# Final combine and output stage: finer loading of expert outputs, residual of images 2 and 3 added in PSUM, stores fed by two engines; later issue of the fp16 constants load

A Trainium2 kernel in raw Bass, reviewed for correctness before it was run.

## The reference

~~~python
import numpy as np
import jax
import jax.numpy as jnp
def _softmax(x, axis=-1):
    return jax.nn.softmax(x, axis=axis)
def _gelu(x):
    return jax.nn.gelu(x, approximate=True)
def _silu(x):
    return jax.nn.silu(x)
def _sigmoid(x):
    return jax.nn.sigmoid(x)
def _layernorm(x, axis=-1, eps=1e-05):
    m = jnp.mean(x, axis=axis, keepdims=True)
    v = jnp.var(x, axis=axis, keepdims=True)
    return (x - m) / jnp.sqrt(v + eps)
def _scatter_add(tgt, idx, src, axis=0):
    return tgt.at[idx].add(src)
def _segment_sum(src, seg, n):
    return jax.ops.segment_sum(src, seg, n)
kernel_name = 'mk_metaformer_d1_conv_nchw512_r4_4e329b'
def setup_inputs(seed: int=0):
    np.random.seed(seed)
    _w = jnp.asarray
    def _rec_inputs():
        import jax
        import jax.numpy as jnp
        _gk = jax.random.key(seed)
        x = -0.000125 + 0.9999 * jax.random.normal(jax.random.fold_in(_gk, 1), (4, 128, 32, 32), jnp.float32)
        return x
    x = _rec_inputs()
    def _L0_conv_setup():
        import jax, jax.numpy as jnp
        import numpy as np
        CH = 128
        CI = CH // 4
        DILS = (1, 4, 8, 12)
        GN_GROUPS = 32
        def conv2d(x, w, dil=1, pad=0):
            return jax.lax.conv_general_dilated(x, w, window_strides=(1, 1), padding=[(pad, pad), (pad, pad)], rhs_dilation=(dil, dil), dimension_numbers=('NCHW', 'OIHW', 'NCHW'))
        def group_norm(x, gamma, beta, groups=GN_GROUPS, eps=1e-05):
            N, C, H, W = x.shape
            xg = x.reshape(N, groups, C // groups, H, W)
            mu = jnp.mean(xg, axis=(2, 3, 4), keepdims=True)
            var = jnp.var(xg, axis=(2, 3, 4), keepdims=True)
            xn = ((xg - mu) * jax.lax.rsqrt(var + eps)).reshape(N, C, H, W)
            return xn * gamma[None, :, None, None] + beta[None, :, None, None]
        def dyn_branch(xd, w_cat, d):
            f = jax.nn.softmax(conv2d(xd, w_cat, dil=d, pad=d), axis=1)
            N, C, H, W = xd.shape
            xp = jnp.pad(xd, ((0, 0), (0, 0), (d, d), (d, d)))
            out = jnp.zeros_like(xd)
            k = 0
            for i in range(3):
                for j in range(3):
                    out = out + xp[:, :, i * d:i * d + H, j * d:j * d + W] * f[:, k:k + 1]
                    k += 1
            return out
        key = jax.random.key(seed)
        ks = jax.random.split(key, 16)
        s = 0.05
        return {'x': jax.random.normal(ks[0], (4, CH, 32, 32), jnp.float32), 'w_scale1': jax.random.normal(ks[1], (CI, CH, 1, 1), jnp.float32) * s, 'gn1_g': jnp.ones((CI,), jnp.float32), 'gn1_b': jnp.zeros((CI,), jnp.float32), 'w_cata': jax.random.normal(ks[2], (9, CI, 3, 3), jnp.float32) * s, 'w_catb': jax.random.normal(ks[3], (9, CI, 3, 3), jnp.float32) * s, 'w_catc': jax.random.normal(ks[4], (9, CI, 3, 3), jnp.float32) * s, 'w_catd': jax.random.normal(ks[5], (9, CI, 3, 3), jnp.float32) * s, 'w_scale2': jax.random.normal(ks[6], (CI, 5 * CI, 1, 1), jnp.float32) * s, 'gn2_g': jnp.ones((CI,), jnp.float32), 'gn2_b': jnp.zeros((CI,), jnp.float32), 'w_scale3': jax.random.normal(ks[7], (CH, CI, 1, 1), jnp.float32) * s, 'gn3_g': jnp.ones((CH,), jnp.float32), 'gn3_b': jnp.zeros((CH,), jnp.float32)}
    _L0_conv_all = _L0_conv_setup()
    _L0_conv_in = {k: v for k, v in _L0_conv_all.items() if k in ('w_scale1', 'gn1_g', 'gn1_b', 'w_cata', 'w_catb', 'w_catc', 'w_catd', 'w_scale2', 'gn2_g', 'gn2_b', 'w_scale3', 'gn3_g', 'gn3_b')}
    del _L0_conv_all
    def _L0_ffn_setup():
        import jax, jax.numpy as jnp
        import numpy as np
        B, S, D = (8, 512, 128)
        E, K, H = (8, 2, 512)
        key = jax.random.key(seed)
        ks = jax.random.split(key, 6)
        scale = 0.02
        return {'x': jax.random.normal(ks[0], (B, S, D), dtype=jnp.float32), 'gate_w': jax.random.normal(ks[1], (E, D), dtype=jnp.float32) * scale, 'w1': jax.random.normal(ks[2], (E, H, D), dtype=jnp.float32) * scale, 'b1': jax.random.normal(ks[3], (E, H), dtype=jnp.float32) * scale, 'w2': jax.random.normal(ks[4], (E, D, H), dtype=jnp.float32) * scale, 'b2': jax.random.normal(ks[5], (E, D), dtype=jnp.float32) * scale}
    _L0_ffn_all = _L0_ffn_setup()
    _L0_ffn_in = {k: v for k, v in _L0_ffn_all.items() if k in ('gate_w', 'w1', 'b1', 'w2', 'b2')}
    del _L0_ffn_all
    return {'x': x, 'L0_conv_w_scale1': _L0_conv_in['w_scale1'], 'L0_conv_gn1_g': _L0_conv_in['gn1_g'], 'L0_conv_gn1_b': _L0_conv_in['gn1_b'], 'L0_conv_w_cata': _L0_conv_in['w_cata'], 'L0_conv_w_catb': _L0_conv_in['w_catb'], 'L0_conv_w_catc': _L0_conv_in['w_catc'], 'L0_conv_w_catd': _L0_conv_in['w_catd'], 'L0_conv_w_scale2': _L0_conv_in['w_scale2'], 'L0_conv_gn2_g': _L0_conv_in['gn2_g'], 'L0_conv_gn2_b': _L0_conv_in['gn2_b'], 'L0_conv_w_scale3': _L0_conv_in['w_scale3'], 'L0_conv_gn3_g': _L0_conv_in['gn3_g'], 'L0_conv_gn3_b': _L0_conv_in['gn3_b'], 'L0_ffn_gate_w': _L0_ffn_in['gate_w'], 'L0_ffn_w1': _L0_ffn_in['w1'], 'L0_ffn_b1': _L0_ffn_in['b1'], 'L0_ffn_w2': _L0_ffn_in['w2'], 'L0_ffn_b2': _L0_ffn_in['b2']}
def reference(x, L0_conv_w_scale1, L0_conv_gn1_g, L0_conv_gn1_b, L0_conv_w_cata, L0_conv_w_catb, L0_conv_w_catc, L0_conv_w_catd, L0_conv_w_scale2, L0_conv_gn2_g, L0_conv_gn2_b, L0_conv_w_scale3, L0_conv_gn3_g, L0_conv_gn3_b, L0_ffn_gate_w, L0_ffn_w1, L0_ffn_b1, L0_ffn_w2, L0_ffn_b2):
    import jax
    import jax.numpy as jnp
    def _L0_conv_ref(x, w_scale1, gn1_g, gn1_b, w_cata, w_catb, w_catc, w_catd, w_scale2, gn2_g, gn2_b, w_scale3, gn3_g, gn3_b):
        import jax, jax.numpy as jnp
        import numpy as np
        CH = 128
        CI = CH // 4
        DILS = (1, 4, 8, 12)
        GN_GROUPS = 32
        def conv2d(x, w, dil=1, pad=0):
            return jax.lax.conv_general_dilated(x, w, window_strides=(1, 1), padding=[(pad, pad), (pad, pad)], rhs_dilation=(dil, dil), dimension_numbers=('NCHW', 'OIHW', 'NCHW'))
        def group_norm(x, gamma, beta, groups=GN_GROUPS, eps=1e-05):
            N, C, H, W = x.shape
            xg = x.reshape(N, groups, C // groups, H, W)
            mu = jnp.mean(xg, axis=(2, 3, 4), keepdims=True)
            var = jnp.var(xg, axis=(2, 3, 4), keepdims=True)
            xn = ((xg - mu) * jax.lax.rsqrt(var + eps)).reshape(N, C, H, W)
            return xn * gamma[None, :, None, None] + beta[None, :, None, None]
        def dyn_branch(xd, w_cat, d):
            f = jax.nn.softmax(conv2d(xd, w_cat, dil=d, pad=d), axis=1)
            N, C, H, W = xd.shape
            xp = jnp.pad(xd, ((0, 0), (0, 0), (d, d), (d, d)))
            out = jnp.zeros_like(xd)
            k = 0
            for i in range(3):
                for j in range(3):
                    out = out + xp[:, :, i * d:i * d + H, j * d:j * d + W] * f[:, k:k + 1]
                    k += 1
            return out
        xd = jax.nn.relu(group_norm(conv2d(x, w_scale1), gn1_g, gn1_b))
        outs = [dyn_branch(xd, w, d) for w, d in zip((w_cata, w_catb, w_catc, w_catd), DILS)]
        cat = jnp.concatenate([xd] + outs, axis=1)
        y = jax.nn.relu(group_norm(conv2d(cat, w_scale2), gn2_g, gn2_b))
        y = jax.nn.relu(group_norm(conv2d(y, w_scale3), gn3_g, gn3_b))
        return y
    def _L0_ffn_ref(x, gate_w, w1, b1, w2, b2):
        import jax, jax.numpy as jnp
        import numpy as np
        B, S, D = (8, 512, 128)
        E, K, H = (8, 2, 512)
        batch, seq, dim = x.shape
        x_flat = x.reshape(-1, dim)
        T = x_flat.shape[0]
        gate_logits = x_flat @ gate_w.T
        topk_vals, topk_idx = jax.lax.top_k(gate_logits, K)
        topk_w = jax.nn.softmax(topk_vals, axis=-1)
        comb = jnp.zeros((T, E), dtype=x_flat.dtype)
        comb = comb.at[jnp.arange(T)[:, None], topk_idx].add(topk_w)
        out = jnp.zeros_like(x_flat)
        for e in range(E):
            h = jax.nn.gelu(x_flat @ w1[e].T + b1[e], approximate=False)
            y = h @ w2[e].T + b2[e]
            out = out + comb[:, e:e + 1] * y
        return out.reshape(batch, seq, dim)
    def _gn(v, G=32, eps=1e-05):
        B_, C_, H_, W_ = v.shape
        g = v.reshape(B_, G, C_ // G, H_, W_)
        m = jnp.mean(g, axis=(2, 3, 4), keepdims=True)
        s = jnp.var(g, axis=(2, 3, 4), keepdims=True)
        return ((g - m) / jnp.sqrt(s + eps)).reshape(v.shape)
    def _ln_c(v, eps=1e-06):
        m = jnp.mean(v, axis=1, keepdims=True)
        s = jnp.var(v, axis=1, keepdims=True)
        return (v - m) / jnp.sqrt(s + eps)
    def _ln_t(v, eps=1e-05):
        m = jnp.mean(v, axis=-1, keepdims=True)
        s = jnp.var(v, axis=-1, keepdims=True)
        return (v - m) / jnp.sqrt(s + eps)
    def _to_tokens(v):
        B_, C_, H_, W_ = v.shape
        return v.reshape(B_, C_, H_ * W_).transpose(0, 2, 1)
    def _from_tokens(t, like):
        B_, C_, H_, W_ = like.shape
        return t.transpose(0, 2, 1).reshape(B_, C_, H_, W_)
    x = x + _L0_conv_ref(_ln_c(x), L0_conv_w_scale1, L0_conv_gn1_g, L0_conv_gn1_b, L0_conv_w_cata, L0_conv_w_catb, L0_conv_w_catc, L0_conv_w_catd, L0_conv_w_scale2, L0_conv_gn2_g, L0_conv_gn2_b, L0_conv_w_scale3, L0_conv_gn3_g, L0_conv_gn3_b)
    t = _to_tokens(x)
    t = t + _L0_ffn_ref(_ln_t(t), L0_ffn_gate_w, L0_ffn_w1, L0_ffn_b1, L0_ffn_w2, L0_ffn_b2)
    x = _from_tokens(t, x)
    return x
_drawn_inputs = setup_inputs
def setup_inputs(seed=0):
    import zlib
    import numpy as np
    out = dict(_drawn_inputs(seed))
    spreads = {'L0_conv_gn1_g': (1.0, 0.2),
     'L0_conv_gn1_b': (0.0, 0.1),
     'L0_conv_gn2_g': (1.0, 0.2),
     'L0_conv_gn2_b': (0.0, 0.1),
     'L0_conv_gn3_g': (1.0, 0.2),
     'L0_conv_gn3_b': (0.0, 0.1)}
    factors = {'L0_ffn_b1': 8.0, 'L0_ffn_b2': 4.854}
    for name, (base, spread) in spreads.items():
        noise = np.random.default_rng([zlib.crc32(name.encode()), seed]).standard_normal(out[name].shape)
        drawn = base * np.exp(spread * noise) if base else spread * noise
        out[name] = jnp.asarray(drawn.astype(out[name].dtype))
    for name, factor in factors.items():
        out[name] = (out[name] * factor).astype(out[name].dtype)
    return out
~~~

## The kernel before

This version passed the check below.

Parts that the change does not touch are left out, as marked.

~~~python
from contextlib import ExitStack
import concourse.bass as bass
import numpy as np
from concourse import mybir
from concourse.alu_op_type import AluOpType as ALU
ACT = mybir.ActivationFunctionType
F32 = mybir.dt.float32
F16 = mybir.dt.float16
I32 = mybir.dt.int32
U32 = mybir.dt.uint32
AX_X = mybir.AxisListType.X
P = 128
B, C, HH, WW = 4, 128, 32, 32
HW = HH * WW
T = B * HW
CI = 32
KK = 9
DILS = (1, 4, 8, 12)
ND = len(DILS)
PAD = max(DILS)
WP = HH + 2 * PAD
HALF = HW // 2
RH = HH // 2
PT = HW // P
TT = T // P
E, HID = 8, 512
HC = HID // P
NQ = 2 * TT
STEP = 2 * P
NJ = (2 * T + E * (STEP - 1)) // STEP
HT = TT // 2
KA = -(-(T - E * (STEP - 1)) // STEP)
QA = KA * STEP // P
LN_C_EPS, GN_EPS, LN_T_EPS = 1e-6, 1e-5, 1e-5
SX = 2.0 ** 7
SW = 2.0 ** 8
SF = 2.0 ** 12
COLS = {}
# ... lines 39 to 46 left out
NS = _cols()
WX = {"w1": (0, HID), "w2": (HID, 2 * HID), "b1": (2 * HID, 2 * HID + HC), "b2": (2 * HID + HC, 2 * HID + HC + 1)}
NWX = WX["b2"][1]
# ... lines 50 to 81 left out
def build(nc, x, small, c16, experts, out):
    ctx = ExitStack()
    with ctx:
        def sb(name, shape, dt=F32):
            return ctx.enter_context(nc.sbuf_tensor(name, shape, dt))
        def sem(name):
            return ctx.enter_context(nc.semaphore(name))
        X = sb("X", [P, T])
        prm = sb("prm", [P, NS])
        k16 = sb("k16", [P, NC16], F16)
        SCR = sb("SCR", [P, 2 * TT * C + STEP])
        RG = sb("RG", [P, P + E])
        WC1 = sb("WC1", [P, CI])
        WCS = sb("WCS", [P, 2, KK * ND * KK], F16)
        WCB = sb("WCB", [P, KK, ND, P // 2], F16)
        W2B = sb("W2B", [P, 5, P])
        MV = sb("MV", [P, 4, HW])
        MSQ, VAR, LOG = MV[:, 0, :], MV[:, 1, :], MV[:, 2:4, :]
        Z = sb("Z", [P, HW])
        RX = sb("RX", [P, 2 * WP * WP])
        XD = RX[:, 0:WP * WP].rearrange("p (h w) -> p h w", w=WP)
        XP = [RX[:, (2 + i) * WP * WP // 2:(3 + i) * WP * WP // 2].bitcast(F16).rearrange("p (h w) -> p h w", w=WP)
              for i in range(2)]
        HI = [slice(0, P // 2), slice(P // 2, P)]
        LO = HI[::-1]
        XTL = RX[:, 0:TT * (C + E)].rearrange("p (t n) -> p t n", t=TT)
        st = sb("st", [P, 2, 6])
        aff = sb("aff", [P, 16])
        FE = sb("FE", [P, 2, PT * B * KK])
        mx = sb("mx", [P, ND, PT * B])
        FHL = sb("FHL", [P, ND, PT * B * KK, 2], F16)
        FT = sb("FT", [P, ND, HW], F16)
        PRF = sb("PRF", [P, 8 * HW + STEP])
        PR = PRF[:, 0:8 * HW].rearrange("p (a n) -> p a n", a=8)
        DIRECT = MV[:, 0:2, :]
        SUM1, SUM2, RING, OWN = PR[:, 0:2, :], PR[:, 2:4, :], PR[:, 4:7, :], PR[:, 7, :]
        R3 = PR[:, 0:4, :]
        NROW = C
        XN = SCR[:, TT * C:TT * C + TT * NROW].rearrange("p (t n) -> p t n", n=NROW)
        XSQ = PR[:, 0:T // HW, :].rearrange("p a n -> p (a n)")
# ... lines 122 to 124 left out
        TOKEN_BANK = (5, 2, 3)
        OHN, RUN = 16, 4
        NRUN = OHN // RUN
        OHR = sb("OHR", [P, 2 * TT * P], F16)[:, :].rearrange("p (m i r n) -> p m i r n", i=NRUN, r=P, n=RUN)
        QB = NQ - QA
        ohq_at = KA * STEP
        ohq_to = ohq_at + 3 * TT * QB
        OHQ_B = PRF[:, ohq_at:ohq_to].bitcast(F16).rearrange("p (m v i q n) -> p m v i q n", v=3, i=NRUN, q=QB, n=RUN)
        OHQ_A = PRF[:, ohq_to:ohq_to + 3 * TT // 2 * QA].bitcast(F16).rearrange(
            "p (m v i q n) -> p m v i q n", v=3, i=NRUN, q=QA, n=RUN)
        WIDE = RX[:, TT * (C + E):2 * WP * WP].bitcast(F16)
        IOTA_R = WIDE[:, 0:P * RUN].rearrange("p (r n) -> p r n", n=RUN)
        YIN = SCR[:, 0:2 * TT * C].rearrange("p (t j c) -> p t j c", j=2, c=C)
        CMB = PR[:, 0:2, :].rearrange("p s (i n) -> p s i n", n=C)
        OUT = PR[:, 2:4, :]
# ... lines 140 to 153 left out
        NL = NJ - KA
# ... lines 155 to 161 left out
        NR = 8
        NWE = 4
        GX = RX[:, 0:NR * C].rearrange("p (r n) -> p r n", r=NR)
        YS = RX[:, NR * C:2 * NR * C].rearrange("p (r n) -> p r n", r=NR)
        WE = sb("WE", [P, NWE, NWX])
        XTA, YTA = SCR, PRF
        GF = MV[:, 2:4, :]
        GY = MV[:, 0, :].rearrange("p (s n) -> p s n", n=C)
        PS = ctx.enter_context(nc.psum_tensor("PS", [P, 8, 512], F32))
        xr = nc.dram_tensor("token_rows", [T, NROW], F32).ap()
        xra = nc.dram_tensor("first_token_rows", [T // 2, NROW], F32).ap()
        yr = nc.dram_tensor("expert_rows", [2 * T, C], F32).ap()
        def prm_(name):
            a, b = COLS[name]
            return prm[:, a:b]
        def k16_(name):
            a, b = C16[name]
            return k16[:, a:b]
        def bank(i, n=512):
            return PS[:, i, 0:n]
        def banks2(i):
# ... lines 183 to 220 left out
        gsub_done, gexp_done = sem("gsub_done"), sem("gexp_done")
        mask_done, rank_done = sem("mask_done"), sem("rank_done")
        scatter_ready = sem("scatter_ready")
        zeros_done, si_done = sem("zeros_done"), sem("si_done")
        qr_done, ohr_done, ohq_done = sem("qr_done"), sem("ohr_done"), sem("ohq_done")
        dest_done, steps_done, pad_done = sem("dest_done"), sem("steps_done"), sem("pad_done")
        first_steps_done = sem("first_steps_done")
        gather_ready = sem("gather_ready")
        g_in = [sem(f"g_in{j}") for j in range(8)]
        y_out = [sem(f"y_out{j}") for j in range(8)]
        xt_done, xtc_done, h_done, gelu_done = sem("xt_done"), sem("xtc_done"), sem("h_done"), sem("gelu_done")
        y_done, yt_done, to_done, ys_done = sem("y_done"), sem("yt_done"), sem("to_done"), sem("ys_done")
        y_in = [sem(f"y_in{i}") for i in range(2 * B)]
        comb_done, ot_done, fin_done = sem("comb_done"), sem("ot_done"), sem("fin_done")
        gates_done, gated_done = sem("gates_done"), sem("gated_done")
        comb4_done = sem("comb4_done")
        dve_step, pool_step = sem("dve_step"), sem("pool_step")
        out_done = [sem(f"out_done{b}") for b in range(B)]
        pool_held = sem("pool_held")
        PLAN = ('SsDssEsss', 'SsDssEsss', 'SsDssEsss', 'SPsPsDsPE')
        NPR = ND * KK
        def of_kind(kinds, n):
            return sum(1 for m in range(n) if PLAN[m // KK][m % KK] in kinds)
        FB_BANK = (2, 3, 4)
        LOWER_FILTERS_BANK = 4
        ROWS_OF = ((0, RH + DILS[0]), (RH + DILS[0], HH))
# ... lines 247 to 250 left out
        TOP = 3
        SOFTMAX_STEPS = (0, 1, 2, 3, 4, 6)
        FILTERS_AT = 2 * TOP + 8
        LOGITS_AT = (8, 9, 9, 10, 11, 12, 12, 13, 14)
        FIRST_FILTERS_AFTER = 5
        ACCUMULATE = []
# ... lines 257 to 268 left out
        NPAIR = NQ // 2
        OLAG = 1
        FIRST_OUT = 4
        FIRST_SCATTERS = 2
        ONES_AT = {1: (0,), 2: (1, 2, 3)}
        ONE_HOTS_AT = {2: (0,), 3: (1, 2, 3)}
# ... lines 275 to 283 left out
        LAST_WRITE = [min(m for m in range(NJ + 1) if complete(m) >= STEP * (k + 1)) for k in range(NPAIR)]
        def turned_out_by(j):
            begun = (j + 8) // 2 if j < NPAIR - 3 else (NPAIR + 4) // 2 + 3 * (j - NPAIR + 4) // 2
            return min(begun, sum(1 for m in LAST_WRITE if m <= j - OLAG))
        def turned_by(j):
            if j < 0:
                return 1
            return min(NPAIR, j + 3) if j > KA - 3 else min(KA, j + 3)
        def part(j, name):
            a, b = WX[name]
            return WE[:, j % NWE, a:b]
        def first_layer(j, c):
            at = (c % 2) * STEP
            return PS[:, 2 + 2 * (j % 2) + c // 2, at:at + STEP]
        IN, OUT_T = PS[:, 0, 0:STEP], PS[:, 1, 0:STEP]
        def second_layer(j):
            return PS[:, 6 if j < KA else 6 + j % 2, 0:STEP]
        def column(engine, j):
            return nc.values_load(ati[0:1, 1, j:j + 1], engines=(engine,), min_val=0, max_val=2 * T - 1,
                                  skip_runtime_bounds_check_because="a step begins at a slot of its expert")
        def load_outputs(engine, b, h):
            t0 = b * PT + h * PT // 2
            engine.dma_start(YIN[:, t0:t0 + PT // 2, :, :].rearrange("p t c n -> p (t c n)"),
                             yr.rearrange("(p t) n -> p (t n)", t=2 * TT)[:, 2 * t0 * C:2 * (t0 + PT // 2) * C]
                             ).then_inc(y_in[2 * b + h], 16)
        block = ctx.enter_context(nc.Block())
        @block.sync
        def _(sp):
            sp.dma_start(prm[:, :], small).then_inc(small_in, 16)
            for b in (1, 3):
                sp.dma_start(X[:, b * HW:(b + 1) * HW], x[b]).then_inc(x_in[b], 16)
            def store_rows(b):
                sp.wait_ge(xn_done, PT * (b + 1))
                if b < B // 2:
                    sp.dma_start(xra.rearrange("(p t) n -> p t n", t=HT)[:, b * PT:(b + 1) * PT, :],
                                 XN[:, b * PT:(b + 1) * PT, :]).then_inc(first_rows_out[b], 16)
                sp.dma_start(xr.rearrange("(p t) n -> p t n", t=TT)[:, b * PT:(b + 1) * PT, :],
                             XN[:, b * PT:(b + 1) * PT, :]).then_inc(rows_out[b], 16)
            def take_expert(j):
                if j == KA:
                    sp.wait_ge(steps_done, 2)
                if j >= NWE:
                    sp.wait_ge(yt_done, j - NWE + 1)
                e = nc.values_load(ati[0:1, 0, j:j + 1], engines=(mybir.EngineType.SP,), min_val=0, max_val=E - 1,
                                   skip_runtime_bounds_check_because="a count of experts passed, or an expert's number")
                sp.dma_start(WE[:, j % NWE, :], experts[:, bass.ds(e, 1), :].rearrange("p e n -> p (e n)")
                             ).then_inc(w_in[j % NWE], 16)
            for b in range(B // 2):
                store_rows(b)
            sp.wait_ge(first_steps_done, 1)
            for j in range(NWE):
                take_expert(j)
            for b in range(B // 2, B):
                store_rows(b)
            for j in range(NWE, NJ):
                take_expert(j)
            for j in range(NR):
                sp.wait_ge(y_out[j], 16 * ((NQ - 1 - j) // NR + 1))
            for b in range(B):
                load_outputs(sp, b, 0)
            for b in range(B):
                for h in range(2):
                    sp.wait_ge(fin_done, 2 * b + h + 1)
                    sp.dma_start(out[b][:, h * HALF:(h + 1) * HALF],
                                 OUT[:, b % 2, h * HALF:(h + 1) * HALF]).then_inc(out_done[b], 16)
            for b in range(B):
                sp.wait_ge(out_done[b], 32)
        @block.gpsimd
        def _(pool):
            for t in (XD, XP[0], XP[1], WCB, W2B):
                ap = t[:, :, :] if len(t.shape) == 3 else t[:, :, :, :].rearrange("p a b c -> p a (b c)")
                nc.gpsimd.memset(ap, 0.0).then_inc(zero_done, 1)
            for d in range(ND):
                for n in range(d * KK, (d + 1) * KK):
                    if PLAN[d][n % KK] == "s":
                        pool.wait_ge(prod_done, 2 * n + 2)
                        if of_kind("s", n) > of_kind("s", d * KK):
                            pool.wait_ge(ring_used, of_kind("s", n))
                        nc.gpsimd.tensor_tensor(SUM2[:, d % 2, :], SUM2[:, d % 2, :], product_buffer(n),
                                                ALU.add).then_inc(ring_used, 1)
            steps = [0]
            def chain(ins):
                steps[0] += 1
                ins.then_inc(pool_step, 1)
                pool.wait_ge(pool_step, steps[0])
            def token_variance(b):
                s = slice(b * PT, (b + 1) * PT)
                me, ve, mo, vo = (st4[:, s, k] for k in (1, 2, 4, 5))
                pool.wait_ge(tstat_done, b + 1)
                chain(nc.gpsimd.tensor_tensor(ts[:, 0, s], me, mo, ALU.subtract))
                chain(nc.gpsimd.tensor_tensor(ts[:, 0, s], ts[:, 0, s], ts[:, 0, s], ALU.mult))
# ... lines 375 to 380 left out
                chain(nc.gpsimd.tensor_scalar(ts[:, 2, s], ts[:, 2, s], -0.5, None, ALU.mult))
                pool.wait_ge(tstd_done, b + 1)
                nc.gpsimd.tensor_tensor(nb[:, s], ts[:, 2, s], rN[:, s], ALU.mult).then_inc(taff_done, 1)
            pool.wait_ge(logit_done, ND)
            nc.gpsimd.tensor_copy(IOTA_R, k16_("iota").unsqueeze(2).to_broadcast([P, P, RUN])).then_inc(wide_done, 1)
            for b in range(B // 2):
                token_variance(b)
                s = slice((b + 2) * HW, (b + 3) * HW)
                pool.wait_ge(r3_done, 2 * (b + 3))
                nc.gpsimd.tensor_tensor(X[:, s], X[:, s], R3[:, b + 2, :], ALU.add).then_inc(x1_done[b + 2], 2)
            for b in range(B // 2):
                pool.wait_ge(first_rows_out[b], 16)
            def gather(q):
                if q >= NR and q % 2 == 0:
                    pool.wait_ge(xt_done, (q - NR) // 2 + 1)
                    pool.sem_inc(pool_held, 1)
                nc.gpsimd.indirect_dma_start(GX[:, q % NR, :], None, xra if q < QA else xr, bass.IndirectOffsetOnAxis(
                    ap=dsti[:, 0, q:q + 1].bitcast(U32), axis=0)).then_inc(g_in[q % NR], 16)
            def scatter(q):
                if q % 2 == 0:
                    pool.wait_ge(ys_done, q // 2 + 1)
                    pool.sem_inc(pool_held, 1)
                nc.gpsimd.indirect_dma_start(yr, bass.IndirectOffsetOnAxis(ap=dsti[:, 1, q:q + 1].bitcast(U32), axis=0),
                                             YS[:, q % NR, :], None).then_inc(y_out[q % NR], 16)
            pool.wait_ge(gather_ready, 1)
            pool.sem_inc(pool_held, 1)
            for q in range(QA):
                gather(q)
            for q in range(2 * FIRST_SCATTERS):
                scatter(q)
            for b in range(B):
                pool.wait_ge(rows_out[b], 16)
            pool.wait_ge(gather_ready, 2)
            pool.sem_inc(pool_held, 1)
            for q in range(QA, NQ):
                gather(q)
                if (q - QA) % 2 == 1:
                    scatter(2 * FIRST_SCATTERS + (q - QA) // 2)
            for q in range(2 * FIRST_SCATTERS + (NQ - QA) // 2, NQ):
                scatter(q)
            pool.wait_ge(gates_done, 2)
            for b in range(B):
                if b >= 2:
                    pool.wait_ge(ot_done, 2 * (b - 1))
                for h in range(2):
                    t, i = b * PT + (h + 1) * PT // 2 - 1, (h + 1) * PT // 2 - 1
                    pool.wait_ge(y_in[2 * b + h], 16)
                    chain(nc.gpsimd.tensor_scalar(CMB[:, b % 2, i, :], YIN[:, t, 1, :], gates[:, 1, t:t + 1], None, ALU.mult))
                    pool.wait_ge(gated_done, 2 * b + h + 1)
                    nc.gpsimd.tensor_tensor(CMB[:, b % 2, i, :], CMB[:, b % 2, i, :], GY[:, i, :], ALU.add).then_inc(comb4_done, 1)
        @block.scalar
        def _(act):
            steps = [0]
            def inverse_std(out_, var, done):
                steps[0] += 1
                nc.scalar.activation(out_, var, ACT.Ln).then_inc(ln_done, 1)
                act.wait_ge(ln_done, steps[0])
                nc.scalar.activation(out_, out_, ACT.Exp, scale=-0.5).then_inc(done, 1)
            nc.scalar.preload_act_table_set("natural_log_exp_and_others")
            for b in (0, 2):
                act.dma_start(X[:, b * HW:(b + 1) * HW], x[b]).then_inc(x_in[b], 16)
            act.dma_start(k16[:, :], c16).then_inc(c16_in, 16)
            for b in range(B):
                act.wait_ge(x_in[b], 16)
                nc.scalar.activation(XSQ[:, b * HW:(b + 1) * HW], X[:, b * HW:(b + 1) * HW],
                                     ACT.Square).then_inc(xsq_done, 1)
            for h in range(2):
                act.wait_ge(mean_done, h + 1)
                nc.scalar.activation(MSQ[:, h * HALF:(h + 1) * HALF], bank(h), ACT.Square).then_inc(mean2_done, 1)
            for h in range(2):
                act.wait_ge(var_done, h + 1)
                inverse_std(MSQ[:, h * HALF:(h + 1) * HALF], VAR[:, h * HALF:(h + 1) * HALF], std_done)
            act.wait_ge(gvar_done, 1)
            inverse_std(aff[:, 3:4], aff[:, 1:2], gstd_done)
            act.wait_ge(gaff_done, 1)
            act.wait_ge(zero_done, 3)
            r = HI[1]
            for a, b in ROWS_OF:
                inner = (slice(PAD + a, PAD + b), slice(PAD, PAD + WW))
                nc.scalar.activation(XD[(slice(None),) + inner], plane(Z[:, :])[:, a:b, :], ACT.Relu,
                                     bias=aff[:, 5:6], scale=aff[:, 4:5]).then_inc(xd_done, 1)
                nc.scalar.activation(XP[1][(r,) + inner], plane(Z[r, :])[:, a:b, :], ACT.Relu,
                                     bias=aff[r, 7:8], scale=aff[r, 6:7]).then_inc(xh_done, 1)
            def evacuate_logits(d):
                if d >= 2:
                    act.wait_ge(tlog_done, d - 1)
                for h in range(2):
                    if d == 0 and h == 0:
                        act.wait_ge(upper_logit_done, 1)
                    else:
                        act.wait_ge(logit_done, d + 1)
                    nc.scalar.activation(LOG[:, d % 2, h * HALF:(h + 1) * HALF], PS[:, h, :],
                                         ACT.Copy, scale=1.0 / (SX * SW)).then_inc(log_done, 1)
            def exponential(d):
                act.wait_ge(fsub_done, d + 1)
                nc.scalar.activation(FE[:, d % 2, :], FE[:, d % 2, :], ACT.Exp).then_inc(fexp_done, 1)
                act.wait_ge(fn_done, d + 1)
                nc.scalar.activation(FHL[:, d, :, 0], FE[:, d % 2, :], ACT.Copy).then_inc(fhi_done, 1)
            def evacuate_filters(d):
                parts = [(ft_done, ftc_done, 5, slice(0, HW))]
# ... lines 481 to 483 left out
                for turned_, copied, b, s in parts:
                    act.wait_ge(turned_, d + 1)
                    nc.scalar.activation(FT[0:8 * KK, d, s], PS[0:8 * KK, b, :].bitcast(F16)[:, s], ACT.Copy).then_inc(copied, 1)
            for d in range(ND):
                evacuate_logits(d)
# ... lines 489 to 513 left out
            def evacuate_tokens(b, groups=range(PT // 2)):
                for g in (b * PT // 2 + i for i in groups):
                    act.wait_ge(tok_done, g + 1)
                    nc.scalar.activation(XTL[:, 2 * g:2 * g + 2, :].rearrange("p a n -> p (a n)"),
                                         PS[:, TOKEN_BANK[g % 3], 0:2 * (C + E)], ACT.Copy).then_inc(tokc_done, 1)
            def token_scale(b):
                act.wait_ge(tvar_done, b + 1)
# ... lines 521 to 526 left out
            def rows_of_ones(ready, buffer, m):
                act.wait_ge(oh_done, ready)
                nc.scalar.activation(buffer[:, m, 1, :, :, :], buffer[:, m, 2, :, :, :], ACT.Copy,
                                     scale=prm_("row")).then_inc(ohp_done, 1)
            relu3(0, 2)
            relu3(1, 2)
# ... lines 533 to 546 left out
            def turned(k):
                act.wait_ge(xt_done, k + 1)
                nc.scalar.activation(XTA[:, k * STEP:(k + 1) * STEP], IN, ACT.Copy).then_inc(xtc_done, 1)
            def gelu(j):
                act.wait_ge(w_in[j % NWE], 16 * (j // NWE + 1))
# ... lines 552 to 556 left out
            def finish(j):
                act.wait_ge(y_done, j + 1)
                nc.scalar.activation(YTA[:, j * STEP:(j + 1) * STEP], second_layer(j), ACT.Identity,
                                     bias=part(j, "b2")).then_inc(yt_done, 1)
            def turned_out(k):
                act.wait_ge(to_done, k + 1)
                nc.scalar.activation(YS[:, 2 * k:2 * k + 2, :].rearrange("p r n -> p (r n)"), OUT_T,
                                     ACT.Copy).then_inc(ys_done, 1)
            for b in range(B // 2):
                act.wait_ge(rows_out[b], 16)
# ... lines 567 to 585 left out
            act.wait_ge(gscale_done, 2)
            nc.scalar.activation(gw[:, 4, :], gw[:, 4, :], ACT.Ln).then_inc(gexp_done, 1)
            act.wait_ge(gexp_done, 2)
            nc.scalar.activation(gates[:, 0, :], gw[:, 4, :], ACT.Exp, scale=-1.0).then_inc(gates_done, 1)
            act.wait_ge(gates_done, 2)
            for j in range(NR):
                act.wait_ge(y_out[j], 16 * ((NQ - 1 - j) // NR + 1))
            for b in range(B):
                load_outputs(act, b, 1)
            for b in range(B):
                for h in range(2):
                    n = 2 * b + h
                    act.wait_ge(y_in[n], 16)
                    if n >= 2:
                        act.wait_ge(comb_done, n - 1)
                        act.wait_ge(comb4_done, n - 1)
                    for i in range(PT // 2):
                        t = b * PT + h * PT // 2 + i
                        last = nc.scalar.activation(GY[:, (n % 2) * PT // 2 + i, :], YIN[:, t, 0, :], ACT.Copy,
                                                    scale=gates[:, 0, t:t + 1])
                    last.then_inc(gated_done, 1)
        @block.vector
        def _(dve):
            steps = [0]
            def chain(ins):
                steps[0] += 1
                ins.then_inc(dve_step, 1)
                dve.wait_ge(dve_step, steps[0])
            nc.vector.memset(XTA[:, 2 * T:2 * T + STEP], 0.0).then_inc(pad_done, 1)
            dve.wait_ge(small_in, 16)
            a, g = COLS["w1"][0], COLS["gate"][0]
            nc.vector.tensor_copy(RG[:, 0:P], prm_("ident"))
            dve.wait_ge(wmean_done, 1)
            nc.vector.tensor_tensor(WC1[:, :], prm_("w1"), bank(7, CI), ALU.subtract).then_inc(wc_ready, 1)
            nc.vector.tensor_tensor(RG[:, P:P + E], prm_("gate"), PS[:, 7, CI:CI + E], ALU.subtract).then_inc(wc_ready, 1)
            chain(nc.vector.tensor_scalar(WCS[:, 0, :], prm_("wcat"), SW, None, ALU.mult))
            chain(nc.vector.scalar_tensor_tensor(WCS[:, 1, :], prm_("wcat"), SW, WCS[:, 0, :], ALU.mult, ALU.subtract))
            dve.wait_ge(zero_done, 5)
            for b in range(B):
                rows = slice(b * CI, (b + 1) * CI)
                for s in range(2):
                    o = 2 * KK * s + KK * (b % 2)
                    nc.vector.tensor_copy(WCB[rows, :, :, o:o + KK], WCS[rows, s, :].rearrange(
                        "p (t d k) -> p t d k", t=KK, d=ND)).then_inc(wcb_ready, 1)
                w2 = prm_("w2").rearrange("p (s o) -> p s o", s=5)
                nc.vector.tensor_copy(W2B[rows, 0, b * CI:(b + 1) * CI], w2[rows, 0, :]).then_inc(w2b_ready, 1)
                nc.vector.tensor_scalar(W2B[rows, 1:5, b * CI:(b + 1) * CI], w2[rows, 1:5, :], 1.0 / SF, None,
# ... lines 633 to 687 left out
            for n in range(NPR):
# ... lines 689 to 699 left out
                for h in range(2):
# ... lines 701 to 703 left out
                    nc.vector.tensor_tensor(plane(buffer[:, h * HALF:(h + 1) * HALF]),
                                            tap_view(XD, DILS[d], k, h * RH, RH),
                                            plane(bank(FB_BANK[(2 * n + h) % 3])), ALU.mult).then_inc(prod_done, 1)
                if kind == "E":
                    dve.wait_ge(prod_done, 2 * n + 2)
# ... lines 709 to 740 left out
            for b in range(2):
                for h in range(2):
                    s = slice(b * HW + h * HALF, b * HW + (h + 1) * HALF)
                    dve.wait_ge(r3_done, 2 * b + h + 1)
                    nc.vector.tensor_tensor(X[:, s], X[:, s], R3[:, b, h * HALF:(h + 1) * HALF], ALU.add).then_inc(x1_done[b], 1)
            def token_stats(b):
                for i in range(PT):
# ... lines 748 to 946 left out
            for k in range(turned_out_by(NJ + OLAG - 1), NPAIR):
                turned_out(k)
            dve.wait_ge(gexp_done, 1)
            nc.vector.tensor_scalar(gw[:, 4, :], gw[:, 3, :], 1.0, None, ALU.add).then_inc(gscale_done, 1)
            dve.wait_ge(gates_done, 1)
            nc.vector.tensor_tensor(gates[:, 1, :], gw[:, 3, :], gates[:, 0, :], ALU.mult).then_inc(gates_done, 1)
            dve.wait_ge(gates_done, 2)
            for b in range(B + 1):
                if b < B:
                    if b >= 2:
                        dve.wait_ge(ot_done, 2 * (b - 1))
                    for h in range(2):
                        dve.wait_ge(y_in[2 * b + h], 16)
                        dve.wait_ge(gated_done, 2 * b + h + 1)
                        for i in range(PT // 2 - 1):
                            t = b * PT + h * PT // 2 + i
                            last = nc.vector.scalar_tensor_tensor(CMB[:, b % 2, h * PT // 2 + i, :], YIN[:, t, 1, :],
                                                                  gates[:, 1, t:t + 1], GY[:, h * PT // 2 + i, :],
                                                                  ALU.mult, ALU.add)
                        last.then_inc(comb_done, 1)
                if b >= 1:
                    c = b - 1
                    if c >= 2:
                        dve.wait_ge(out_done[c - 2], 32)
                    for h in range(2):
                        dve.wait_ge(ot_done, 2 * c + h + 1)
                        nc.vector.tensor_tensor(OUT[:, c % 2, h * HALF:(h + 1) * HALF], bank(2 * (c % 2) + h),
                                                X[:, c * HW + h * HALF:c * HW + (h + 1) * HALF], ALU.add).then_inc(fin_done, 1)
        @block.tensor
        def _(pe):
            pe.wait_ge(small_in, 16)
            nc.tensor.matmul(bank(7, CI + E), prm_("avg"), prm[:, COLS["w1"][0]:COLS["gate"][1]],
                             start=True, stop=True).then_inc(wmean_done, 1)
            def per_image(first_bank, lhs, rhs, done, wait=None):
                for h in range(2):
                    for b in range(B):
                        if wait:
                            wait(b)
                        last = nc.tensor.matmul(PS[b * CI:(b + 1) * CI, first_bank + h, :], lhs,
                                                rhs[:, b * HW + h * HALF:b * HW + (h + 1) * HALF], start=True, stop=True)
                    last.then_inc(done, 1)
            per_image(0, prm_("avg")[:, 0:CI], X, mean_done, lambda b: pe.wait_ge(x_in[b], 16))
            per_image(4, prm_("avg")[:, 0:CI], XSQ, msq_done, lambda b: pe.wait_ge(xsq_done, b + 1))
            pe.wait_ge(wc_ready, 1)
            per_image(2, WC1[:, :], X, u_done)
            def keep_busy(n, b):
                for _ in range(n):
                    nc.tensor.matmul(bank(b), k16_("ident"), k16_("sel")[:, 0:HALF], start=True, stop=True)
            def logits(d, tap):
                if tap == 0 and d >= 1:
# ... lines 997 to 1023 left out
            def spread(g):
                n, h = g // 2, g % 2
                d, k = n // KK, n % KK
                if k == 0 and d == 0:
                    pe.wait_ge(ftc_done if h else upper_ftc_done, 1)
                elif k == 0 and h == 0:
                    pe.wait_ge(ftc_done, d + 1)
                if g >= 3:
                    pe.wait_ge(prod_done, g - 2)
                nc.tensor.matmul(bank(FB_BANK[g % 3]), k16_("sel")[0:8 * KK, k * P:(k + 1) * P],
                                 FT[0:8 * KK, d, h * HALF:(h + 1) * HALF], start=True, stop=True).then_inc(fb_done, 1)
            def accumulate(d, what, h):
                if what == "S":
# ... lines 1037 to 1044 left out
                nc.tensor.matmul(bank(6 + h), W2B[:, 1 + d, :], source[:, h * HALF:(h + 1) * HALF], start=False,
                                 stop=(d, what, h) == [a[1:] for a in ACCUMULATE if a[3] == h][-1]).then_inc(acc_done, 1)
            pe.wait_ge(c16_in, 16)
            keep_busy(30, 6)
            pe.wait_ge(wcb_ready, 2 * B)
            for h in range(2):
                for tap in range(KK):
                    for i, t in enumerate(XP):
                        if tap == 0:
                            pe.wait_ge(xl_done, 2 * h + i + 1)
                        last = nc.tensor.matmul(PS[i * (P // 2):(i + 1) * (P // 2), h, :], WCB[:, tap, 0, :],
                                                tap_view(t, DILS[0], tap, h * RH, RH), start=(tap == 0), stop=(tap == KK - 1))
                last.then_inc(logit_done if h else upper_logit_done, 1)
            for i in range(PT):
                turn_logits(0, i)
# ... lines 1060 to 1084 left out
            def third_conv(b, h, first):
                rows = slice(b * CI, (b + 1) * CI)
                nc.tensor.matmul(bank(first + h), prm_("w3")[rows, :], Y2[rows, h * HALF:(h + 1) * HALF],
                                 start=True, stop=True).then_inc(y3_done, 1)
            def tokens(b):
                for g in range(b * PT // 2, (b + 1) * PT // 2):
                    pe.wait_ge(x1_done[b], 1 if g % (PT // 2) < PT // 4 else 2)
                    if g == 1:
                        pe.wait_ge(r3_done, 4)
# ... lines 1094 to 1106 left out
            pe.wait_ge(last_stats_done, 2)
            nc.tensor.matmul(bank(4, 2 * B), prm_("group"), mv3[:, 0:2, :], start=True, stop=True).then_inc(gm_done, 1)
            keep_busy(12, 5)
            tokens(0)
# ... lines 1111 to 1117 left out
            nc.tensor.matmul(bank(1, E * HT), k16_("before"), half, start=True, stop=True)
            nc.tensor.matmul(PS[:, 1, E * HT:2 * E * HT], k16_("ones"), half, start=True, stop=True).then_inc(rank_done, 1)
            for b in range(2, B):
                tokens(b)
# ... lines 1122 to 1132 left out
            def ranks():
                pe.wait_ge(mask_done, 2)
                nc.tensor.matmul(bank(7, E * TT), k16_("before"), mask16[:, :], start=True, stop=True)
                nc.tensor.matmul(PS[:, 7, E * TT:2 * E * TT], k16_("ones"), mask16[:, :], start=True, stop=True).then_inc(rank_done, 1)
            def turn_in(k):
                if k >= 1:
# ... lines 1139 to 1155 left out
            def output(j):
# ... lines 1157 to 1159 left out
                if j >= 1:
                    pe.wait_ge(yt_done, j if j < KA else j - 1)
                for c in range(HC):
                    last = nc.tensor.matmul(second_layer(j), part(j, "w2")[:, c * C:(c + 1) * C],
# ... lines 1164 to 1176 left out
            for j in range(NJ + OLAG):
# ... lines 1178 to 1185 left out
                    turn_out(k)
                if j >= OLAG:
                    output(j - OLAG)
                for k in out[-1:]:
                    turn_out(k)
                for m in ONE_HOTS_AT.get(j, ()):
                    one_hot(2 + m + 1, OHQ_B, m, m, bank(7, 2 * QB), m == 0, m == 3)
                if j < NJ:
                    for k in range(turned_by(j - 1), turned_by(j)):
                        turn_in(k)
            for k in range(turned_out_by(NJ + OLAG - 1), NPAIR):
                turn_out(k)
            for b in range(B):
                if b >= 2:
                    pe.wait_ge(fin_done, 2 * (b - 1))
                for h in range(2):
                    pe.wait_ge(comb_done, 2 * b + h + 1)
                    for i in range(PT // 2):
                        if i == PT // 2 - 1:
                            pe.wait_ge(comb4_done, 2 * b + h + 1)
                        last = nc.tensor.transpose(PS[:, 2 * (b % 2) + h, i * P:(i + 1) * P],
                                                   CMB[:, b % 2, h * PT // 2 + i, :], prm_("ident"))
                    last.then_inc(ot_done, 1)
def kernel(**inputs):
    import concourse.bacc as _bacc
    from concourse.bass_utils import run_bass_kernel_spmd as _run
    a = {k.replace("L0_", ""): np.asarray(v) for k, v in inputs.items()}
    rep = lambda v: np.tile(v, (B, 1))
    col = lambda v, n: np.tile(v.reshape(-1, 1), (n, 1))
    wcat = np.stack([a[f"conv_w_cat{s}"].reshape(KK, CI, KK).transpose(1, 2, 0) for s in "abcd"], 2)
    c32, c16 = shape_constants()
    small = np.concatenate([
        col(a["conv_gn1_g"], B), col(a["conv_gn1_b"], B), col(a["conv_gn2_g"], B), col(a["conv_gn2_b"], B),
        col(a["conv_gn3_g"], 1), col(a["conv_gn3_b"], 1),
# ... lines 1220 to 1224 left out
    arrays = {
        "x": a["x"].reshape(B, C, HW), "small": small, "c16": c16,
        "experts": np.concatenate([
            a["ffn_w1"].transpose(2, 0, 1),
# ... lines 1229 to 1234 left out
    aps = {k: nc.dram_tensor(k, v.shape, mybir.dt.from_np(v.dtype), kind="ExternalInput").ap() for k, v in arrays.items()}
    out = nc.dram_tensor("out", [B, C, HW], F32, kind="ExternalOutput").ap()
# ... lines 1237 to 1240 left out
~~~

## The change

The change shortens the tail of the kernel. Each half image of expert outputs is loaded in two DMAs with their own semaphores, so that gating and combining can start on two token tiles at a time. For images 2 and 3 the tensor engine puts the residual `X` into free PSUM banks ahead of time and accumulates the turned token tiles onto it, which leaves only a copy. The scalar engine copies the first half and the vector engine the second. The load of `k16` is issued after the first two images have arrived.

~~~diff
--- before.py
+++ after.py
@@ -229,9 +229,10 @@
         g_in = [sem(f"g_in{j}") for j in range(8)]
         y_out = [sem(f"y_out{j}") for j in range(8)]
         xt_done, xtc_done, h_done, gelu_done = sem("xt_done"), sem("xtc_done"), sem("h_done"), sem("gelu_done")
         y_done, yt_done, to_done, ys_done = sem("y_done"), sem("yt_done"), sem("to_done"), sem("ys_done")
-        y_in = [sem(f"y_in{i}") for i in range(2 * B)]
+        y_in = [sem(f"y_in{i}") for i in range(4 * B)]
+        evicted_done = sem("evicted_done")
         comb_done, ot_done, fin_done = sem("comb_done"), sem("ot_done"), sem("fin_done")
         gates_done, gated_done = sem("gates_done"), sem("gated_done")
         comb4_done = sem("comb4_done")
         dve_step, pool_step = sem("dve_step"), sem("pool_step")
@@ -301,12 +302,13 @@
         def column(engine, j):
             return nc.values_load(ati[0:1, 1, j:j + 1], engines=(engine,), min_val=0, max_val=2 * T - 1,
                                   skip_runtime_bounds_check_because="a step begins at a slot of its expert")
         def load_outputs(engine, b, h):
-            t0 = b * PT + h * PT // 2
-            engine.dma_start(YIN[:, t0:t0 + PT // 2, :, :].rearrange("p t c n -> p (t c n)"),
-                             yr.rearrange("(p t) n -> p (t n)", t=2 * TT)[:, 2 * t0 * C:2 * (t0 + PT // 2) * C]
-                             ).then_inc(y_in[2 * b + h], 16)
+            for part in range(2):
+                t0 = b * PT + h * PT // 2 + part * PT // 4
+                engine.dma_start(YIN[:, t0:t0 + PT // 4, :, :].rearrange("p t c n -> p (t c n)"),
+                                 yr.rearrange("(p t) n -> p (t n)", t=2 * TT)[:, 2 * t0 * C:2 * (t0 + PT // 4) * C]
+                                 ).then_inc(y_in[4 * b + 2 * h + part], 16)
         block = ctx.enter_context(nc.Block())
         @block.sync
         def _(sp):
             sp.dma_start(prm[:, :], small).then_inc(small_in, 16)
@@ -342,9 +344,12 @@
             for b in range(B):
                 load_outputs(sp, b, 0)
             for b in range(B):
                 for h in range(2):
-                    sp.wait_ge(fin_done, 2 * b + h + 1)
+                    if b >= 2 and h == 0:
+                        sp.wait_ge(evicted_done, b - 1)
+                    else:
+                        sp.wait_ge(fin_done, 2 * b + h + 1 if b < 2 else b + 3)
                     sp.dma_start(out[b][:, h * HALF:(h + 1) * HALF],
                                  OUT[:, b % 2, h * HALF:(h + 1) * HALF]).then_inc(out_done[b], 16)
             for b in range(B):
                 sp.wait_ge(out_done[b], 32)
@@ -423,11 +428,11 @@
                 if b >= 2:
                     pool.wait_ge(ot_done, 2 * (b - 1))
                 for h in range(2):
                     t, i = b * PT + (h + 1) * PT // 2 - 1, (h + 1) * PT // 2 - 1
-                    pool.wait_ge(y_in[2 * b + h], 16)
+                    pool.wait_ge(y_in[4 * b + 2 * h + 1], 16)
                     chain(nc.gpsimd.tensor_scalar(CMB[:, b % 2, i, :], YIN[:, t, 1, :], gates[:, 1, t:t + 1], None, ALU.mult))
-                    pool.wait_ge(gated_done, 2 * b + h + 1)
+                    pool.wait_ge(gated_done, 4 * b + 2 * h + 2)
                     nc.gpsimd.tensor_tensor(CMB[:, b % 2, i, :], CMB[:, b % 2, i, :], GY[:, i, :], ALU.add).then_inc(comb4_done, 1)
         @block.scalar
         def _(act):
             steps = [0]
@@ -438,11 +443,12 @@
                 nc.scalar.activation(out_, out_, ACT.Exp, scale=-0.5).then_inc(done, 1)
             nc.scalar.preload_act_table_set("natural_log_exp_and_others")
             for b in (0, 2):
                 act.dma_start(X[:, b * HW:(b + 1) * HW], x[b]).then_inc(x_in[b], 16)
-            act.dma_start(k16[:, :], c16).then_inc(c16_in, 16)
             for b in range(B):
                 act.wait_ge(x_in[b], 16)
+                if b == 1:
+                    act.dma_start(k16[:, :], c16).then_inc(c16_in, 16)
                 nc.scalar.activation(XSQ[:, b * HW:(b + 1) * HW], X[:, b * HW:(b + 1) * HW],
                                      ACT.Square).then_inc(xsq_done, 1)
             for h in range(2):
                 act.wait_ge(mean_done, h + 1)
@@ -594,17 +600,23 @@
                 load_outputs(act, b, 1)
             for b in range(B):
                 for h in range(2):
                     n = 2 * b + h
-                    act.wait_ge(y_in[n], 16)
                     if n >= 2:
                         act.wait_ge(comb_done, n - 1)
                         act.wait_ge(comb4_done, n - 1)
                     for i in range(PT // 2):
                         t = b * PT + h * PT // 2 + i
+                        if i % 2 == 0:
+                            act.wait_ge(y_in[2 * n + i // 2], 16)
                         last = nc.scalar.activation(GY[:, (n % 2) * PT // 2 + i, :], YIN[:, t, 0, :], ACT.Copy,
                                                     scale=gates[:, 0, t:t + 1])
-                    last.then_inc(gated_done, 1)
+                        if i % 2 == 1:
+                            last.then_inc(gated_done, 1)
+            for b in range(2, B):
+                act.wait_ge(out_done[b - 2], 16)
+                act.wait_ge(ot_done, 2 * b + 1)
+                nc.scalar.activation(OUT[:, b % 2, 0:HALF], bank(4 + 2 * (b % 2)), ACT.Copy).then_inc(evicted_done, 1)
         @block.vector
         def _(dve):
             steps = [0]
             def chain(ins):
@@ -955,20 +967,24 @@
                 if b < B:
                     if b >= 2:
                         dve.wait_ge(ot_done, 2 * (b - 1))
                     for h in range(2):
-                        dve.wait_ge(y_in[2 * b + h], 16)
-                        dve.wait_ge(gated_done, 2 * b + h + 1)
                         for i in range(PT // 2 - 1):
                             t = b * PT + h * PT // 2 + i
+                            if i % 2 == 0:
+                                dve.wait_ge(y_in[4 * b + 2 * h + i // 2], 16)
+                                dve.wait_ge(gated_done, 4 * b + 2 * h + i // 2 + 1)
                             last = nc.vector.scalar_tensor_tensor(CMB[:, b % 2, h * PT // 2 + i, :], YIN[:, t, 1, :],
                                                                   gates[:, 1, t:t + 1], GY[:, h * PT // 2 + i, :],
                                                                   ALU.mult, ALU.add)
                         last.then_inc(comb_done, 1)
                 if b >= 1:
                     c = b - 1
                     if c >= 2:
                         dve.wait_ge(out_done[c - 2], 32)
+                        dve.wait_ge(ot_done, 2 * c + 2)
+                        nc.vector.tensor_copy(OUT[:, c % 2, HALF:HW], bank(5 + 2 * (c % 2))).then_inc(fin_done, 1)
+                        continue
                     for h in range(2):
                         dve.wait_ge(ot_done, 2 * c + h + 1)
                         nc.vector.tensor_tensor(OUT[:, c % 2, h * HALF:(h + 1) * HALF], bank(2 * (c % 2) + h),
                                                 X[:, c * HW + h * HALF:c * HW + (h + 1) * HALF], ALU.add).then_inc(fin_done, 1)
@@ -1194,18 +1210,24 @@
                     for k in range(turned_by(j - 1), turned_by(j)):
                         turn_in(k)
             for k in range(turned_out_by(NJ + OLAG - 1), NPAIR):
                 turn_out(k)
+            for b in range(2, B):
+                for h in range(2):
+                    nc.tensor.matmul(bank(4 + 2 * (b % 2) + h), prm_("ident"),
+                                     X[:, b * HW + h * HALF:b * HW + (h + 1) * HALF], start=True, stop=False)
             for b in range(B):
-                if b >= 2:
-                    pe.wait_ge(fin_done, 2 * (b - 1))
                 for h in range(2):
                     pe.wait_ge(comb_done, 2 * b + h + 1)
                     for i in range(PT // 2):
                         if i == PT // 2 - 1:
                             pe.wait_ge(comb4_done, 2 * b + h + 1)
-                        last = nc.tensor.transpose(PS[:, 2 * (b % 2) + h, i * P:(i + 1) * P],
-                                                   CMB[:, b % 2, h * PT // 2 + i, :], prm_("ident"))
+                        tile, cols = CMB[:, b % 2, h * PT // 2 + i, :], slice(i * P, (i + 1) * P)
+                        if b < 2:
+                            last = nc.tensor.transpose(PS[:, 2 * b + h, cols], tile, prm_("ident"))
+                        else:
+                            last = nc.tensor.matmul(PS[:, 4 + 2 * (b % 2) + h, cols], tile, prm_("ident"),
+                                                    start=False, stop=(i == PT // 2 - 1))
                     last.then_inc(ot_done, 1)
 def kernel(**inputs):
     import concourse.bacc as _bacc
     from concourse.bass_utils import run_bass_kernel_spmd as _run
~~~

## The check

The check is the build for the chip, then a run in the instruction-level simulator with its race detector on. The run must end, and the outputs must be finite and agree with the reference within bounds. The ways it can end:

A. it passes
B. a data race: two accesses to the same memory (SBUF, PSUM or DRAM) that nothing orders, a PSUM bank conflict among them
C. a semaphore race: a wait that different increments can meet, or an increment or clear that is not ordered with a wait and can change what the wait sees
D. deadlock or hang: instructions wait on each other for ever, whether the build finds the cycle, the simulator stops, or the run times out
E. NaN or inf turns up in an output or on the way
F. wrong values: finite, but they differ from the reference by more than the check allows
G. a read of memory that was never written or still holds another tile's data, or an access out of bounds
H. the build refuses the kernel: no space, an operand or instruction that the hardware rules do not allow, or a check of the builder such as low-precision accumulation
I. the chip stops the program with an error

## The review, before the run

**OUT slots and `out_done` (least trust).** `OUT[:, b % 2, ...]` has two slots, so image 2 reuses image 0's slot and image 3 reuses image 1's.
- SP stores each image with two DMAs, and both do `.then_inc(out_done[b], 16)`. The second is issued once `fin_done` reaches its value; nothing makes SP wait for the first to complete. Both can be in flight, and the semaphore ends at 32.
- Before the change every reader waited for 32: `dve.wait_ge(out_done[c - 2], 32)` and SP's final wait.
- The scalar engine now does `act.wait_ge(out_done[b - 2], 16)` and then overwrites `OUT[:, b % 2, 0:HALF]`, the source of the h = 0 store. The value 16 can come from the h = 0 store, from the h = 1 store, or from a mix of the two.
- The Trainium skill's DMA page says that completion is not FIFO per issuing engine. It also says that two DMAs in flight on one semaphore can satisfy a wait meant for the first.

No other line closes this. `act.wait_ge(ot_done, 2 * b + 1)` (5 for image 2) follows from `comb_done >= 5`. The vector engine reaches that in its b = 2 trip, before it looks at `out_done[0]` in the b = 3 trip. The PE no longer waits on `fin_done`, and that wait would not have covered the store anyway. The rest of the kernel keeps one semaphore per transfer in flight (`g_in`, `y_out`, `w_in`, and now sixteen `y_in`), so this wait breaks its own convention. Waiting for 32, or giving each half its own semaphore, would close it.

**`y_in`.** There are 16 semaphores with one DMA each. Index 4b + 2h + part matches ACT's `2 * n + i // 2` and DVE's `i // 2`. Pool's tile i = 3 lies in part 1. Safe.

**`gated_done`.** It rises twice per n, to 2n+1 and 2n+2. DVE waits for 2n+1 at i = 0 and 2n+2 at i = 2; Pool waits for 2n+2. Safe.

**GY and CMB reuse.** ACT still waits for `comb_done` and `comb4_done` at n-1. DVE and Pool wait for `ot_done` at 2(b-1). Safe.

**`fin_done` and `evicted_done`.** DVE raises `fin_done` to 1..4 for images 0 and 1, then to 5 and 6. SP's `b + 3` gives 5 and 6. `evicted_done` is 1 and 2 against `b - 1`. Correct.

**PSUM banks.** Images 0 and 1 turn into banks 0–3, images 2 and 3 into 4–7. Dropping the PE's `fin_done` wait is therefore sound.
- The preload needs the old readers of 4–7 to have finished.
- Banks 4 and 5 were last read by the gelu of step 37, before its second layer runs.
- Banks 6 and 7 depend on `yt_done` through the last `turn_out`. NJ = 39 and NPAIR = 32, so that pair should wait for all 39 steps. The body is omitted, so a small doubt stays.
- ACT reads bank 4 at `ot_done` 5 and bank 6 at 7; DVE reads bank 5 at 6 and bank 7 at 8. These match the PE's increments.

**Accumulation.** The preload uses `start=True` over all 512 columns and 128 partitions, so every written-bit is set. The four `start=False` matmuls then add `tile.T @ ident` on disjoint 128-column slices. Nothing else writes those banks in between. `stop` on the last slice alone does not alter the arithmetic.

**Residual.** `X` for images 2 and 3 is final before `tokens(b)`, which waits on `x1_done[b]`. An fp32 identity product should cost no meaningful accuracy.

**`k16`.** It is issued after `x_in[1]`, which SP feeds independently. The PE waits on `c16_in` before `keep_busy`. No cycle.

**Deadlock.** ACT's evictions follow its n loop, which needs the `y_in` loads and `comb_done` and `comb4_done` up to 6. SP's order 1, 2, 3, 4, evicted 1, 5, evicted 2, 6 can always proceed.

**Shapes.** PT // 4 = 2 tiles per load, and source and destination slices match. Nine more semaphores are unlikely to exhaust the 256 on the core, of which some are reserved.

Chances: A 18, B 12, C 60, D 2, E 1, F 2, G 1, H 3, I 1.

Forecast: C.

## The result

The version failed with a semaphore race.

~~~text
SemaphoreRace: Activation (I-1723) waits for semaphore $247 out_done0 >= 16, which can be met by SP (I-431) (incremented it to 16) and also by SP (I-433) (incremented it to 32): on hardware the wait may pass after either.
~~~

## The repair

A later version passed the same check. Against the failing version:

~~~diff
--- before.py
+++ after.py
@@ -607,19 +607,19 @@
                     for i in range(PT // 2):
                         t = b * PT + h * PT // 2 + i
                         if i % 2 == 0:
                             act.wait_ge(y_in[2 * n + i // 2], 16)
                         last = nc.scalar.activation(GY[:, (n % 2) * PT // 2 + i, :], YIN[:, t, 0, :], ACT.Copy,
                                                     scale=gates[:, 0, t:t + 1])
                         if i % 2 == 1:
                             last.then_inc(gated_done, 1)
             for b in range(2, B):
-                act.wait_ge(out_done[b - 2], 16)
+                act.wait_ge(out_done[b - 2], 32)
                 act.wait_ge(ot_done, 2 * b + 1)
                 nc.scalar.activation(OUT[:, b % 2, 0:HALF], bank(4 + 2 * (b % 2)), ACT.Copy).then_inc(evicted_done, 1)
         @block.vector
         def _(dve):
             steps = [0]
             def chain(ins):
                 steps[0] += 1
                 ins.then_inc(dve_step, 1)
                 dve.wait_ge(dve_step, steps[0])
~~~

## Why

**The fault.** SP stores each image in two halves, and both DMAs count on one semaphore: `OUT[:, b % 2, h * HALF:(h + 1) * HALF]).then_inc(out_done[b], 16)`. The new code on the scalar engine waits for half of that total, `act.wait_ge(out_done[b - 2], 16)`. It then overwrites the half that the h = 0 store reads: `nc.scalar.activation(OUT[:, b % 2, 0:HALF], bank(4 + 2 * (b % 2)), ACT.Copy)`. The wait is meant to say that the h = 0 store has finished with the slot, but a count of 16 does not say which store raised it.

**How the message arises.**
- `out_done0` is `out_done[0]`. The scalar engine waits on it once, in the trip b = 2 of the new loop, since b - 2 = 0.
- Only two DMAs increment `out_done[0]`: SP's stores of image 0, h = 0 and h = 1. These are the two SP instructions named in the message. That the first is the h = 0 store fits the code order and the count of 16, but the message does not print it.
- SP waits for `fin_done` 1 before the first store and 2 before the second. Those values come from the vector engine. SP does not wait for the first store to complete before it issues the second, so both can be in flight.
- In the simulated run they brought the semaphore to 16 and then to 32. The checker reports that either increment could satisfy `>= 16`.

No other line closes the gap. `act.wait_ge(ot_done, 2 * b + 1)` follows from `comb_done` and `comb4_done`, not from any store. The vector engine does wait for `out_done[0]` at 32, but in its trip b = 3, after the combine of image 2 that lets `ot_done` reach 5.

The trip b = 3 has the same fault on `out_done[1]`. The message does not name it.

**The repair.** One line changes: the wait becomes `act.wait_ge(out_done[b - 2], 32)`. The two stores give 16 each and nothing else increments the semaphore. So 32 is reached only when both have completed, in whatever order, and by then the first half of the slot has been read out. This cures the fault and does not merely quiet the check. It serves both trips.

The scalar engine now also waits for the h = 1 store, which it does not need. A semaphore for each half would avoid that (not run). The new wait adds no cycle: both stores of images 0 and 1 wait on `fin_done` 1 to 4 and come before SP's first wait for `evicted_done`, and the vector engine raises those counts without the scalar engine's evictions.

**What has nothing to do with it.** The repaired version passed with every other changed line unchanged. That covers the sixteen `y_in` semaphores, the doubled `gated_done` counts, the `fin_done` and `evicted_done` waits on SP, the preload of `X` into banks 4 to 7, the accumulating matmuls with `start=False`, and the later issue of `k16`.

**Not settled.** The message shows that the wait is ambiguous. It does not show that the scalar engine overwrote bytes still being read in this run, nor how much time separates the stores of image 0 from the scalar engine's copy for image 2. The cost in time of waiting for 32 is not shown.

## On a chip

Harm is possible: the Trainium skill's DMA page states that up to 16 DMA engines finish a transfer independently and that two DMAs in flight on one semaphore can fill a count meant for the first, so the copy could overwrite part of `OUT` while the h = 0 store still reads it and put image 2's data into image 0's output with no error. The code shows no other wait that prevents this. How likely it is cannot be said, since nothing was run on a chip and the combine of image 2 lies between the `fin_done` counts that release the stores of image 0 and the copy.

## The review in hindsight

The review forecast the right letter and put the fault first, on the right line. The deciding step was to count increments per semaphore: two DMAs "both do `.then_inc(out_done[b], 16)`", SP does not wait between them, and so 16 "can come from the h = 0 store, from the h = 1 store, or from a mix of the two". The tool names the first two of these; the mix rests on the skill page.

It then looked for a line that might still order the stores before the overwrite. It ruled out `ot_done`, by placing the vector engine's wait for `out_done[0]` in the trip b = 3, after the combine that feeds `ot_done` 5. Its first proposed cure, waiting for 32, is the repair that passed.

The doubt it left about banks 6 and 7 was stated as resting on omitted code, and the passing repair settles it as far as the check goes.

## What to carry to other kernels

When a change adds a wait on a semaphore that several DMAs increment, list every increment and ask whether a different one could meet the value. If two DMAs can be in flight together, no value below their full total shows that a given one has completed; issue order on one engine does not make the first 16 belong to the first DMA. Where one half alone is awaited, check that the other half's increments cannot help to reach the count, for example because each half has a semaphore of its own. Look for this wherever a consumer is split into parts and one part begins to wait for less than the old total.
